# Extra TensorE matmuls ahead of the attention column scores, on a bf16 view of the expert weights

A Trainium2 kernel in raw Bass, reviewed for correctness before it was run.

## The reference

~~~python
import numpy as np
import jax
import jax.numpy as jnp
def _softmax(x, axis=-1):
    return jax.nn.softmax(x, axis=axis)
def _gelu(x):
    return jax.nn.gelu(x, approximate=True)
def _silu(x):
    return jax.nn.silu(x)
def _sigmoid(x):
    return jax.nn.sigmoid(x)
def _layernorm(x, axis=-1, eps=1e-05):
    m = jnp.mean(x, axis=axis, keepdims=True)
    v = jnp.var(x, axis=axis, keepdims=True)
    return (x - m) / jnp.sqrt(v + eps)
def _scatter_add(tgt, idx, src, axis=0):
    return tgt.at[idx].add(src)
def _segment_sum(src, seg, n):
    return jax.ops.segment_sum(src, seg, n)
kernel_name = 'mk_seq_preln_d1_jaxref_r8_b267dd'
def setup_inputs(seed: int=0):
    np.random.seed(seed)
    _w = jnp.asarray
    def _L0_attn_setup():
        import jax, jax.numpy as jnp
        import numpy as np
        def _lru_forward(u, nu_log, theta_log, gamma_log, B_re, B_im, C_re, C_im, D):
            Lambda_mod = jnp.exp(-jnp.exp(nu_log))
            theta = jnp.exp(theta_log)
            Lam = Lambda_mod * jnp.cos(theta) + 1j * (Lambda_mod * jnp.sin(theta))
            gamma = jnp.exp(gamma_log)
            Bc = B_re + 1j * B_im
            Cc = C_re + 1j * C_im
            Bu = jnp.einsum('blh,nh->bln', u.astype(jnp.complex64), Bc) * gamma
            a = jnp.broadcast_to(Lam, Bu.shape)
            def combine(e1, e2):
                a1, b1 = e1
                a2, b2 = e2
                return (a1 * a2, a2 * b1 + b2)
            _, x = jax.lax.associative_scan(combine, (a, Bu), axis=1)
            y = jnp.einsum('bln,on->blo', x, Cc).real + jnp.einsum('blh,oh->blo', u, D)
            return y
        key = jax.random.key(seed)
        ks = jax.random.split(key, 9)
        Bb, L, H, N = (8, 256, 128, 64)
        rmin, rmax, max_phase = (0.0, 1.0, 6.283)
        u = jax.random.normal(ks[0], (Bb, L, H), jnp.float32)
        u1 = jax.random.uniform(ks[1], (N,), jnp.float32, 0.0001, 1.0)
        nu_log = jnp.log(-0.5 * jnp.log(u1 * (rmax + rmin) * (rmax - rmin) + rmin ** 2))
        u2 = jax.random.uniform(ks[2], (N,), jnp.float32, 0.0001, 1.0)
        theta_log = jnp.log(max_phase * u2)
        Lambda_mod = jnp.exp(-jnp.exp(nu_log))
        gamma_log = jnp.log(jnp.sqrt(1.0 - Lambda_mod ** 2))
        B_re = jax.random.normal(ks[3], (N, H), jnp.float32) / np.float32(np.sqrt(2 * H))
        B_im = jax.random.normal(ks[4], (N, H), jnp.float32) / np.float32(np.sqrt(2 * H))
        C_re = jax.random.normal(ks[5], (H, N), jnp.float32) / np.float32(np.sqrt(N))
        C_im = jax.random.normal(ks[6], (H, N), jnp.float32) / np.float32(np.sqrt(N))
        D = jax.random.normal(ks[7], (H, H), jnp.float32) / np.float32(np.sqrt(H))
        return dict(u=u, nu_log=nu_log, theta_log=theta_log, gamma_log=gamma_log, B_re=B_re, B_im=B_im, C_re=C_re, C_im=C_im, D=D)
    _L0_attn_in = _L0_attn_setup()
    def _L0_ffn_setup():
        import jax, jax.numpy as jnp
        import numpy as np
        EPS = 1e-05
        TOP_K = 2
        def _rmsnorm(x, w):
            xf = x.astype(jnp.float32)
            rms = jax.lax.rsqrt(jnp.mean(xf * xf, axis=-1, keepdims=True) + EPS)
            return (xf * rms).astype(x.dtype) * w
        def _attention(x, wq, wk, wv, wo, num_heads=16):
            B, S, H = x.shape
            D = H // num_heads
            q = (x @ wq.T).reshape(B, S, num_heads, D)
            k = (x @ wk.T).reshape(B, S, num_heads, D)
            v = (x @ wv.T).reshape(B, S, num_heads, D)
            scale = 1.0 / jnp.sqrt(jnp.float32(D)).astype(x.dtype)
            scores = jnp.einsum('bqhd,bkhd->bhqk', q, k) * scale
            probs = jax.nn.softmax(scores, axis=-1)
            out = jnp.einsum('bhqk,bkhd->bqhd', probs, v).reshape(B, S, H)
            return out @ wo.T
        def _moe(x, gate_w, w1, w2, w3):
            B, S, H = x.shape
            xf = x.reshape(-1, H)
            logits = xf @ gate_w.T
            rw, sel = jax.lax.top_k(logits, TOP_K)
            rw = jax.nn.softmax(rw.astype(jnp.float32), axis=-1).astype(x.dtype)
            E = gate_w.shape[0]
            out = jnp.zeros_like(xf)
            for e in range(E):
                we = jnp.sum(jnp.where(sel == e, rw, 0.0), axis=-1)
                h = jax.nn.silu(xf @ w1[e].T) * (xf @ w3[e].T)
                out = out + h @ w2[e].T * we[:, None]
            return out.reshape(B, S, H)
        key = jax.random.key(seed)
        ks = jax.random.split(key, 10)
        H, I, E, NH = (128, 256, 8, 16)
        B, S = (2, 256)
        s = 0.02
        return {'x': jax.random.normal(ks[0], (B, S, H), jnp.float32), 'ln1_w': jnp.ones((H,), jnp.float32), 'ln2_w': jnp.ones((H,), jnp.float32), 'wq': jax.random.normal(ks[1], (H, H), jnp.float32) * s, 'wk': jax.random.normal(ks[2], (H, H), jnp.float32) * s, 'wv': jax.random.normal(ks[3], (H, H), jnp.float32) * s, 'wo': jax.random.normal(ks[4], (H, H), jnp.float32) * s, 'gate_w': jax.random.normal(ks[5], (E, H), jnp.float32) * s, 'w1': jax.random.normal(ks[6], (E, I, H), jnp.float32) * s, 'w2': jax.random.normal(ks[7], (E, H, I), jnp.float32) * s, 'w3': jax.random.normal(ks[8], (E, I, H), jnp.float32) * s}
    _L0_ffn_in = _L0_ffn_setup()
    _d = {'L0_attn_u': _L0_attn_in['u'], 'L0_attn_nu_log': _L0_attn_in['nu_log'], 'L0_attn_theta_log': _L0_attn_in['theta_log'], 'L0_attn_gamma_log': _L0_attn_in['gamma_log'], 'L0_attn_B_re': _L0_attn_in['B_re'], 'L0_attn_B_im': _L0_attn_in['B_im'], 'L0_attn_C_re': _L0_attn_in['C_re'], 'L0_attn_C_im': _L0_attn_in['C_im'], 'L0_attn_D': _L0_attn_in['D'], 'L0_ffn_ln1_w': _L0_ffn_in['ln1_w'], 'L0_ffn_ln2_w': _L0_ffn_in['ln2_w'], 'L0_ffn_wq': _L0_ffn_in['wq'], 'L0_ffn_wk': _L0_ffn_in['wk'], 'L0_ffn_wv': _L0_ffn_in['wv'], 'L0_ffn_wo': _L0_ffn_in['wo'], 'L0_ffn_gate_w': _L0_ffn_in['gate_w'], 'L0_ffn_w1': _L0_ffn_in['w1'], 'L0_ffn_w2': _L0_ffn_in['w2'], 'L0_ffn_w3': _L0_ffn_in['w3']}
    _x0 = _d['L0_attn_u']
    _d['L0_attn_u'] = jax.random.normal(jax.random.fold_in(jax.random.key(seed), 1), (4, 1024, 128), dtype=_x0.dtype)
    del _x0
    return _d
def reference(L0_attn_u, L0_attn_nu_log, L0_attn_theta_log, L0_attn_gamma_log, L0_attn_B_re, L0_attn_B_im, L0_attn_C_re, L0_attn_C_im, L0_attn_D, L0_ffn_ln1_w, L0_ffn_ln2_w, L0_ffn_wq, L0_ffn_wk, L0_ffn_wv, L0_ffn_wo, L0_ffn_gate_w, L0_ffn_w1, L0_ffn_w2, L0_ffn_w3):
    def _L0_attn_ref(u, nu_log, theta_log, gamma_log, B_re, B_im, C_re, C_im, D):
        import jax, jax.numpy as jnp
        import numpy as np
        def _lru_forward(u, nu_log, theta_log, gamma_log, B_re, B_im, C_re, C_im, D):
            Lambda_mod = jnp.exp(-jnp.exp(nu_log))
            theta = jnp.exp(theta_log)
            Lam = Lambda_mod * jnp.cos(theta) + 1j * (Lambda_mod * jnp.sin(theta))
            gamma = jnp.exp(gamma_log)
            Bc = B_re + 1j * B_im
            Cc = C_re + 1j * C_im
            Bu = jnp.einsum('blh,nh->bln', u.astype(jnp.complex64), Bc) * gamma
            a = jnp.broadcast_to(Lam, Bu.shape)
            def combine(e1, e2):
                a1, b1 = e1
                a2, b2 = e2
                return (a1 * a2, a2 * b1 + b2)
            _, x = jax.lax.associative_scan(combine, (a, Bu), axis=1)
            y = jnp.einsum('bln,on->blo', x, Cc).real + jnp.einsum('blh,oh->blo', u, D)
            return y
        return _lru_forward(u, nu_log, theta_log, gamma_log, B_re, B_im, C_re, C_im, D)
    def _L0_ffn_ref(x, ln1_w, ln2_w, wq, wk, wv, wo, gate_w, w1, w2, w3):
        import jax, jax.numpy as jnp
        import numpy as np
        EPS = 1e-05
        TOP_K = 2
        def _rmsnorm(x, w):
            xf = x.astype(jnp.float32)
            rms = jax.lax.rsqrt(jnp.mean(xf * xf, axis=-1, keepdims=True) + EPS)
            return (xf * rms).astype(x.dtype) * w
        def _attention(x, wq, wk, wv, wo, num_heads=16):
            B, S, H = x.shape
            D = H // num_heads
            q = (x @ wq.T).reshape(B, S, num_heads, D)
            k = (x @ wk.T).reshape(B, S, num_heads, D)
            v = (x @ wv.T).reshape(B, S, num_heads, D)
            scale = 1.0 / jnp.sqrt(jnp.float32(D)).astype(x.dtype)
            scores = jnp.einsum('bqhd,bkhd->bhqk', q, k) * scale
            probs = jax.nn.softmax(scores, axis=-1)
            out = jnp.einsum('bhqk,bkhd->bqhd', probs, v).reshape(B, S, H)
            return out @ wo.T
        def _moe(x, gate_w, w1, w2, w3):
            B, S, H = x.shape
            xf = x.reshape(-1, H)
            logits = xf @ gate_w.T
            rw, sel = jax.lax.top_k(logits, TOP_K)
            rw = jax.nn.softmax(rw.astype(jnp.float32), axis=-1).astype(x.dtype)
            E = gate_w.shape[0]
            out = jnp.zeros_like(xf)
            for e in range(E):
                we = jnp.sum(jnp.where(sel == e, rw, 0.0), axis=-1)
                h = jax.nn.silu(xf @ w1[e].T) * (xf @ w3[e].T)
                out = out + h @ w2[e].T * we[:, None]
            return out.reshape(B, S, H)
        h = x + _attention(_rmsnorm(x, ln1_w), wq, wk, wv, wo)
        h = h + _moe(_rmsnorm(h, ln2_w), gate_w, w1, w2, w3)
        return h
    x = L0_attn_u
    x = x + _L0_attn_ref(_layernorm(x, axis=-1), L0_attn_nu_log, L0_attn_theta_log, L0_attn_gamma_log, L0_attn_B_re, L0_attn_B_im, L0_attn_C_re, L0_attn_C_im, L0_attn_D)
    x = x + _L0_ffn_ref(_layernorm(x, axis=-1), L0_ffn_ln1_w, L0_ffn_ln2_w, L0_ffn_wq, L0_ffn_wk, L0_ffn_wv, L0_ffn_wo, L0_ffn_gate_w, L0_ffn_w1, L0_ffn_w2, L0_ffn_w3)
    return x
_drawn_inputs = setup_inputs
def setup_inputs(seed=0):
    import zlib
    import numpy as np
    out = dict(_drawn_inputs(seed))
    spreads = {'L0_ffn_ln1_w': (1.0, 0.6), 'L0_ffn_ln2_w': (1.0, 0.6)}
    factors = {'L0_ffn_wq': 8.0,
     'L0_ffn_wk': 8.0,
     'L0_ffn_wv': 8.0,
     'L0_ffn_wo': 8.0,
     'L0_ffn_gate_w': 8.0,
     'L0_ffn_w1': 8.0,
     'L0_ffn_w2': 8.0,
     'L0_ffn_w3': 8.0}
    for name, (base, spread) in spreads.items():
        noise = np.random.default_rng([zlib.crc32(name.encode()), seed]).standard_normal(out[name].shape)
        drawn = base * np.exp(spread * noise) if base else spread * noise
        out[name] = jnp.asarray(drawn.astype(out[name].dtype))
    for name, factor in factors.items():
        out[name] = (out[name] * factor).astype(out[name].dtype)
    return out
~~~

## The kernel before

This version passed the check below.

Parts that the change does not touch are left out, as marked.

~~~python
from contextlib import ExitStack
import numpy as np
import concourse.bass as bass
from concourse import mybir
F32 = mybir.dt.float32
BF16 = mybir.dt.bfloat16
F32R = mybir.dt.float32r
I32 = mybir.dt.int32
U32 = mybir.dt.uint32
ALU = mybir.AluOpType
ACT = mybir.ActivationFunctionType
AX_X = mybir.AxisListType.X
P = 128
B, L, H = 4, 1024, 128
NS = 64
NH, HD = 16, 8
NE, INTER = 8, 256
TILES = L // P
HQ = 4
NQ = NH // HQ
QUADS = B * NQ
HALF = 512
PARTS = 3
PAIRED = 6
CROSS = PAIRED * HD
Q_PLACES = (slice(0, 3), slice(3, 5), slice(5, 6))
K_PLACES = (slice(1, 6, 2), slice(2, 5, 2), slice(0, 1))
TWO_ONES = float(np.array([0x3F803F80], np.uint32).view(np.float32)[0])
ROWS = CROSS + PARTS
ODD = 64
VW = 32
BLOCKS = B * L // HALF
EARLY = BLOCKS - 2
CAP_A, CAP_B = EARLY * HALF, 2 * HALF
TILES_A, TILES_B = 56, 24
TILES_T = TILES_A + TILES_B
RW = H + 4
SPARE = 2 * B * L
YR = 8
ROWS_A, ROWS_B = (NE - 1) * CAP_A + TILES_A * P, (NE - 1) * CAP_B + TILES_B * P
BIG = 3.0e38
IC = INTER // P
EPS = 1e-5
ROUND = 1.5 * 2.0 ** 23
TWO_PI = (6.28125, 0.0019350051879882812, 3.0199159819567e-07)
# ... lines 46 to 56 left out
def build_program(nc, x, nu2, theta2, gamma_row, b_pack, b_swap, c_re_t, c_im_t, d_t, ln1, ln2,
# ... lines 58 to 60 left out
    with ctx:
        def sb(name, shape, dt=F32):
            return ctx.enter_context(nc.sbuf_tensor(name, shape, dt))
        def sem(name):
            return ctx.enter_context(nc.semaphore(name))
        q_parts = nc.dram_tensor("q_parts", [QUADS * CROSS, HQ * L], BF16).ap()
        k_parts = nc.dram_tensor("k_parts", [QUADS * CROSS, HQ * L], BF16).ap()
        by_token = nc.dram_tensor("by_token", [SPARE + ROWS_A + ROWS_B, H], F32).ap()
        ps = ctx.enter_context(nc.psum_tensor("ps", [P, 8, 512], F32))
        by_expert_rows = nc.dram_tensor("by_expert_rows", [ROWS_A + ROWS_B, RW], F32).ap()
        ws = sb("ws", [P, 4, L])
        wk4 = sb("wk4", [P, 4, L])
        vall = sb("vall", [P, QUADS, TILES, HQ * HD])
        w13 = sb("w13", [P, 2, NE, INTER])
        xacc = sb("xacc", [P, B * TILES, H])
        zres = sb("zres", [P, B * TILES, H])
        att = sb("att", [P, QUADS, TILES, HQ * HD])
        wB = sb("wB", [P, 2, P])
        wC = sb("wC", [P, 2, H])
        wD = sb("wD", [P, H])
        wq = sb("wq", [P, H])
        wk = sb("wk", [P, H])
        wv = sb("wv", [P, H])
        wo = sb("wo", [P, H])
        wgate = sb("wgate", [P, NE])
        w2 = sb("w2", [P, NE, IC, H])
        gam = sb("gam", [P, P])
        ln1c = sb("ln1c", [P, 1])
        ln2c = sb("ln2c", [P, 1])
        ident = sb("ident", [P, P])
        nu = sb("nu", [P, 1])
        th = sb("th", [P, 1])
        lam = sb("lam", [P, 1])
        trig = sb("trig", [P, 16])
        tables = att[:, :, :, :].rearrange("p n t c -> p (n t c)")
        cos_t, sin_t = tables[:, 0:L], tables[:, L:2 * L]
        sgn_sin = tables[:, 2 * L:3 * L]
        u_nat, u_T, a_nat, a_T = (ws[:, i, :] for i in range(4))
        bu_back, state_back, x_cos, x_sin = (wk4[:, i, :] for i in range(4))
        st6 = sb("st6", [P, B * TILES, 6])
        mvx = sb("mvx", [P, B * TILES, 2])
        rx = sb("rx", [P, 3, B * TILES])
        mv = sb("mv", [P, TILES, 2])
        small = sb("small", [P, 8, 16])
        front_raw = sb("front_raw", [P, 5 * L])
        qk3 = front_raw[:, 0:PARTS * L].bitcast(BF16).rearrange("p (w a l) -> p w a l", w=2, a=PARTS)
        rest = front_raw[:, PARTS * L:(PARTS + 2) * L].rearrange("p (w l) -> p w l", w=2)
        prob = sb("prob", [P, 8, HALF])
        packs = sb("packs", [P, 4 * L])
        kpack = packs[:, 0:2 * L].bitcast(BF16).rearrange("p (s a l) -> p s a l", s=2, a=HQ // 2)
        qpack = packs[:, 2 * L:4 * L].bitcast(BF16).rearrange("p (s h a q) -> p s h a q", s=2, h=2, a=HQ // 2)
        kpack_f = packs[:, 0:2 * L]
        qpack_f = packs[:, 2 * L:4 * L].rearrange("p (s n) -> p s n", s=2)
        vpad = sb("vpad", [P, 2, TILES, HQ, VW])
        smax = sb("smax", [P, 2, 2, HQ // 2, 4, 2])
        nmax = sb("nmax", [P, 2, HQ // 2, 4])
        mpart = sb("mpart", [P, 2, PARTS, HQ // 2, 4], BF16)
        mrest = sb("mrest", [P, 2, HQ // 2, 4])
        mtr = sb("mtr", [HQ * 4 * PARTS, P], BF16)
        ident16 = sb("ident16", [P, P], BF16)
        oT = sb("oT", [P, HALF])
        rden = sb("rden", [P, 4 * HQ])
        tri = sb("tri", [P, P])
        ones = sb("ones", [P, P])
        earlier = sb("earlier", [P, NE * NE])
        iota8 = sb("iota8", [P, NE])
        lane = sb("lane", [P, 1])
        iota_t = sb("iota_t", [P, TILES_A])
        ebase = sb("ebase", [P, 2, NE])
        run = sb("run", [P, 5, NE])
        ranks = sb("ranks", [P, 2, 4, NE])
        logit = sb("logit", [P, 4, NE])
        pick = sb("pick", [P, 2, 4, NE])
        work = sb("work", [P, 2, 4, NE])
        hot = sb("hot", [P, 4, NE])
        gap = sb("gap", [P, 4])
        weigh = sb("weigh", [P, 2, 4])
        power = sb("power", [P, 4])
        tanh = sb("tanh", [P, 4])
        slot_f = sb("slot_f", [P, 2, 4])
        slots = sb("slots", [P, 2, 2, 4], I32)
        token = sb("token", [P, 4])
        share = sb("share", [P, 2, B * TILES])
        counts = sb("counts", [P, 3, NE])
        late_run = sb("late_run", [P, 9, NE])
        front = front_raw[:, 0:4 * L]
        a_stage, a_T3, a_out, h_sq = (front[:, i * HALF:(i + 1) * HALF] for i in range(4))
        h_rows = front[:, 4 * HALF:4 * HALF + 4 * RW].rearrange("p (k c) -> p k c", k=4)
        h_T = front[:, 4 * HALF + 4 * RW:5 * HALF + 4 * RW]
        sorted_rows = vall[:, :, :, :].rearrange("p n t c -> p (n t c)")
        x_nat = sorted_rows[:, 0:12 * RW].rearrange("p (g k c) -> p g k c", g=3, k=4)
        y_nat = wk4[:, :, :].rearrange("p a (b n) -> p (a b) n", n=HALF)
        LAST = 12 * RW
        h_last = sorted_rows[:, LAST:LAST + 4 * RW].rearrange("p (k c) -> p k c", k=4)
        top = sorted_rows[:, LAST + 4 * RW:LAST + 4 * RW + 32].rearrange("p (k e) -> p k e", k=4)
        topi = sorted_rows[:, LAST + 4 * RW + 32:LAST + 4 * RW + 64].bitcast(U32).rearrange("p (k e) -> p k e", k=4)
        topf = sorted_rows[:, LAST + 4 * RW + 64:LAST + 4 * RW + 72].rearrange("p (s k) -> p s k", s=2)
        same = sorted_rows[:, LAST + 4 * RW + 72:LAST + 4 * RW + 84].rearrange("p (g k) -> p g k", g=3)
        dest = sorted_rows[:, LAST + 4 * RW + 96:LAST + 4 * RW + 96 + TILES_T].bitcast(I32).rearrange("p (g k) -> p g k", k=4)
        y_two = packs[:, :].rearrange("p (t s h) -> p t s h", t=16, s=2)
        past = front[:, 5 * HALF + 4 * RW:5 * HALF + 4 * RW + TILES_A * NE].rearrange("p (n e) -> p n e", e=NE)
        skipped = h_sq[:, 0:TILES_A * NE].rearrange("p (n e) -> p n e", e=NE)
        place_f = front[:, 7 * HALF:7 * HALF + 4 * TILES_A].rearrange("p (k n) -> p k n", k=4)
        row_of = front[:, 7 * HALF + 4 * TILES_A:7 * HALF + 4 * TILES_A + TILES_T]
        table = front[:, 8 * HALF - 2 * TILES_T:8 * HALF].bitcast(I32).rearrange("p (k n) -> p k n", k=2)
        x_T = ws[:, 0, :].rearrange("p (g n) -> p g n", g=2)
        flat13 = w13[:, :, :, :].rearrange("p j e c -> p (j e c)")
        flat_ws = ws[:, :, :].rearrange("p i l -> p (i l)")
        gact = flat_ws[:, L:L + 2 * INTER].rearrange("p (b n) -> p b n", b=2)
# ... lines 170 to 221 left out
        stored = sem("stored")
        def bank(i, n=1):
            return ps[:, i:i + n, :].rearrange("p a n -> p (a n)")
        def loop(eng, first, end):
            return nc.Fori(first, end, engines=bass.OrderedEngineSet([eng.engine]), hint_back_edge=True)
        block = ctx.enter_context(nc.Block())
        UNITS = 2 * TILES * HQ
        JOB = UNITS // 2
        PAIRS = UNITS // 2
        RING = 8
        START = 3
        TURN = 5
        LEAD = 24
        PACK = 16 * 12
        ROW_ITEMS = PAIRS + 2
        COL_ITEMS = UNITS + 2
        ROW_SKEW = LEAD - 1
        PV_BANK = 7
        def row_pos(g, i, opening=False):
            return ROW_SKEW + 2 * g + i + (1 if g >= 3 or opening else 0) + (1 if g >= 11 else 0)
        O_LATE, O_OWN = ROW_SKEW + 6, ROW_SKEW + 23
        def pair_pos(p, opening=False):
            if p < LEAD:
                return p if opening else row_pos(4 + p // 2, p % 2) - ROW_ITEMS
            return row_pos((p - LEAD) // 2, (p - LEAD) % 2, opening and p < PAIRS - 2)
        FRONT_AT_GROUP = {0: (4, 7, 9, 5, 3, 5, 9), 1: (6, 7, 9, 7, 3, 5, 9), 2: (8, 7, 9, 9, 3, 5, 9),
                          3: (10, 7, 9, 11, 3, 5, 9), 4: (12, 7, 9, 13, 1, 3, 8), 5: (13, 9, 11, 14, 1, 3, 8)}
        EXTRA = [{} for _ in range(QUADS)]
# ... lines 250 to 261 left out
        ITEMS = [UNITS + sum(map(len, EXTRA[q].values())) for q in range(QUADS)]
        def col_pos(v, q):
            return 1 + sum(ITEMS[:q]) + v + sum(len(names) for g, names in EXTRA[q].items() if g < v // HQ)
        def item_pos(name, q):
            for g, names in EXTRA[q].items():
# ... lines 267 to 269 left out
        ALL_COLS = col_pos(UNITS - 1, QUADS - 1) + 1
        LAST_ROWS = (QUADS - 1) * ROW_ITEMS
        O_LAST = LAST_ROWS + pair_pos(PAIRS - 1) + 1
        FINAL_BANK = 6
        G0, J0 = 6, 10
        def row_banks(pos):
            return 2 * (pos % 2)
        def col_bank(pos):
            return 4 + pos % 3
        X_BANK, FRONT_BANK, UP_BANK, Y_BANK = 0, 1, 2, 6
        def up_bank(j):
# ... lines 281 to 283 left out
        FINAL_USER = J0 + 1
        GROUPS_A, GROUPS = TILES_A // 4, TILES_T // 4
        LATE = {J0 + j: item for j, item in {
            1: ("turn_a", 6), 3: ("project", 6), 5: ("turn_a", 7), 7: ("project", 7), 11: ("turn_h", 6),
            13: ("logits", 6), 15: ("turn_h", 7), 18: ("ranks", 6), 20: ("logits", 7), 25: ("ranks", 7)}.items()}
        LATE_POS = {item: n for n, item in enumerate(LATE.values())}
        COMBINE = 67
        scale = float(np.float32(1.0) / np.sqrt(np.float32(HD)))
        @block.sync
        def _(sp):
            for b in range(B):
                sp.dma_start(xacc[:, b * TILES:(b + 1) * TILES, :],
                             x[b].rearrange("(t p) h -> p t h", p=P)).then_inc(x_in[b], 16)
            for dst, src in ((w13[:, 0], w1_t), (w13[:, 1], w3_t), (w2[:, :], w2_t)):
                sp.dma_start(dst, src).then_inc(wl_in, 16)
            sp.wait_ge(zeros, 3)
            FILL = (ROWS_A + ROWS_B) // (16 * P)
# ... lines 301 to 305 left out
            def save_parts(b):
                for part, ready in enumerate((hi_ready, mid_ready, third_ready)):
                    for w, (dram, places) in enumerate(((q_parts, Q_PLACES), (k_parts, K_PLACES))):
                        sp.wait_ge(ready, b * 2 + (w + 1))
                        copies = len(range(PAIRED)[places[part]])
                        for j in range(NQ):
                            rows = dram[bass.ds(b * (NQ * CROSS) + j * CROSS, CROSS), :].rearrange(
                                "(s d) (h l) -> (d h) s l", s=PAIRED, h=HQ)
                            sp.dma_start(rows[:, places[part], :],
                                         qk3[32 * j:32 * j + 32, w, part, :].unsqueeze(1)
# ... lines 316 to 323 left out
            def load_q(n, slot, half):
                for par in range(2):
                    for first, last, r in ((0, 32, par * ODD), (32, CROSS, par * ODD + 32 + PARTS)):
                        sp.dma_start(
                            qpack[r:r + last - first, slot, half, :, :],
                            q_parts[bass.ds(n * CROSS + first, last - first), :]
                            .rearrange("r (a b l) -> r a b l", b=2, l=L)[:, :, par, half * HALF:(half + 1) * HALF]
                        ).then_inc(pack_in[slot], 16)
            def place_maxima(slot, half):
# ... lines 333 to 337 left out
            BATCH_PARTS = 16 * 2 * PARTS * NQ
# ... lines 339 to 376 left out
            def load_y(t):
                if t >= 4:
                    sp.wait_ge(added, 4 * (t - 3))
                sp.dma_start(y_two[:, t % 4 * 4:t % 4 * 4 + 4, :, :],
                             by_token[t * 2 * HALF:(t + 1) * 2 * HALF, :]
                             .rearrange("(k p s) h -> p k s h", k=4, s=2)).then_inc(y_in[t % 4], 16)
            def store(t):
                sp.wait_ge(added, 4 * t + 4)
                sp.dma_start(out[t * HALF:(t + 1) * HALF, :].rearrange("(t p) h -> p t h", p=P),
                             xacc[:, t * 4:t * 4 + 4, :]).then_inc(stored, 16)
            for r in range(2):
# ... lines 388 to 415 left out
        def _(gp):
# ... lines 417 to 459 left out
            def fill_values(n, slot):
                gp.tensor_copy(vpad[:, slot, :, :, 0:HD],
                               vall[:, bass.ds(n, 1), :, :].rearrange("p a t (h d) -> p (a t) h d", h=HQ)
                               ).then_inc(vpad_in, 1)
            def normalise(dst, src, mean, rstd, n, done, by):
# ... lines 465 to 569 left out
            def place_tokens(t, ranks_saved):
# ... lines 571 to 591 left out
                gp.sem_inc(passed, 1)
                step(gp.tensor_scalar(token[:, :], token[:, :], float(2 * HALF), None, ALU.add))
                gp.sem_inc(passed, 1)
            def scatter(t, n):
# ... lines 596 to 692 left out
            for j in range(J0 - 3, TILES_T):
# ... lines 694 to 703 left out
                gp.wait_ge(y_saved, j + 1)
                for _ in range(2 if j % 3 == 2 or waiting and waiting[0][0] == EARLY + 1 else 1):
                    if waiting:
                        scatter(*waiting.pop(0))
# ... lines 708 to 712 left out
        def _(act):
# ... lines 714 to 734 left out
            act.wait_ge(consts, 13)
            act.activation(ident16[:, :], ident[:, :], ACT.Copy).then_inc(ident_ready, 1)
            act.mul(wC[NS:P, 0, :], wC[NS:P, 0, :], -1.0).then_inc(b_scaled, 1)
            act.mul(wC[:, 1, :], wC[:, 1, :], -1.0).then_inc(b_scaled, 1)
            def save_u(b):
                act.wait_ge(u_turned, b + 1)
                act.activation(u_T, bank(0, 2), ACT.Copy).then_inc(uT_saved, 1)
            steps = [0]
            def normalise(dst, src, t0, negative_mean, rstd, done):
# ... lines 744 to 761 left out
            def act_batch(b, has_next, first=False):
                if has_next:
                    save_u(b + 1)
                act.wait_ge(a_turned, b + 1)
                act.activation(a_T, bank(0, 2), ACT.Copy, scale=ln1c[:, 0:1]).then_inc(aT_saved, 1)
                if not first:
                    act.wait_ge(parts_out, b * (16 * 2 * PARTS * NQ))
                for w in range(2):
                    act.wait_ge(qk_done, b * 2 + (w + 1))
                    act.activation(qk3[:, w, 0, :], bank(2 + 2 * w, 2), ACT.Copy,
                                   scale=(scale, 1.0)[w]).then_inc(hi_ready, 1)
                if b + 2 < B:
# ... lines 774 to 792 left out
            def col_copy(name, q, k):
                pos = item_pos(name, q)
                act.wait_ge(col_full, pos + 1)
                src = ps[:, col_bank(pos), :]
                if name in ("m_own", "m_next"):
                    ins = act.activation(mtr[:, :], src[0:HQ * 4 * PARTS, 0:P], ACT.Copy)
                elif name == "turn_a":
                    ins = act.activation(a_T3, src, ACT.Copy)
# ... lines 801 to 811 left out
            def save_o(units, half):
                act.wait_ge(pv_done, units + ((half + 1) * JOB + RING))
                act.activation(oT[:, :], bank(PV_BANK), ACT.Copy).then_inc(o_saved, 1)
            def shares(k):
                act.wait_ge(f_gap, k + 1)
                act.activation(tanh[:, :], gap[:, :], ACT.Tanh, scale=0.5).then_inc(f_tanh, 1)
            def exp_group(g, q):
                for v in range(4 * g, 4 * g + 4):
                    pos = col_pos(v, q)
                    act.wait_ge(col_full, pos + 1)
                    act.wait_ge(pv_done, UNITS * q + v + 1)
                    act.activation(prob[:, v % RING, :], bank(col_bank(pos)), ACT.Exp).then_inc(col_free, 1)
                if g == 8:
                    save_o(UNITS * q, 0)
# ... lines 826 to 829 left out
            def save_x(group):
                act.wait_ge(x_turned, group + 1)
                if group >= 2:
                    act.wait_ge(up_done, 4 * (group - 1))
                act.activation(x_T[:, group % 2, :], bank(X_BANK), ACT.Copy, scale=ln2c[:, 0:1]).then_inc(x_saved, 1)
            def act_quad(q):
                for g in range(START, 16):
                    exp_group(g, q)
                    if q == QUADS - 1 and g == G0 - 1:
                        save_x(0)
                    if q == QUADS - 1 and g >= G0:
                        j = g - G0
                        gate(j)
# ... lines 843 to 860 left out
            act.wait_ge(col_full, 1)
            act.activation(mtr[:, :], ps[0:HQ * 4 * PARTS, col_bank(0), 0:P], ACT.Copy).then_inc(col_free, 1)
            act.wait_ge(zero_out, 16 * 4)
            for g in range(START):
# ... lines 865 to 867 left out
            def save_y(j):
                group = j // 4
                act.wait_ge(down_done, j + 1)
                if group >= YR and j % 4 == 0:
                    act.wait_ge(y_out[group % YR], 16 * 4 * (group // YR))
                act.activation(y_nat[:, group % YR, j % 4 * H:(j % 4 + 1) * H],
                               ps[:, y_bank(j), 0:H], ACT.Copy).then_inc(y_saved, 1)
            def late_copy(name, t):
                act.wait_ge(fr_full, LATE_POS[name, t] + 1)
                src = bank(FRONT_BANK)
                if name == "turn_a":
                    ins = act.activation(a_T3, src, ACT.Copy)
# ... lines 880 to 886 left out
            for j in range(J0, TILES_T):
                gate(j)
                if j >= J0 + 2:
                    save_y(j - 2)
                if j % 4 == 2 and j + 2 < TILES_T:
                    save_x(j // 4 + 1)
                if j in LATE and LATE[j][0] != "project":
                    late_copy(*LATE[j])
                    if LATE[j][0] == "ranks":
# ... lines 896 to 899 left out
        def _(dve):
# ... lines 901 to 972 left out
            def states(step, b):
                dve.wait_ge(bu_done, b + 1)
                dve.tensor_tensor(bu_back, bank(2, 2), cos_t[:, :], ALU.mult)
                step(dve.tensor_tensor(state_back, bank(4, 2), sgn_sin[:, :], ALU.mult))
                dve.sem_inc(bu_read, 1)
                step(dve.tensor_tensor(bu_back, bu_back, state_back, ALU.add))
                step(dve.tensor_tensor_scan(state_back, lam[:, 0:1].to_broadcast([P, L]), bu_back, 0.0, ALU.mult, ALU.add))
                for half in range(2):
                    c = slice(half * HALF, (half + 1) * HALF)
                    dve.tensor_tensor(x_cos[:, c], state_back[:, c], cos_t[:, c], ALU.mult).then_inc(z_ready, 1)
                    dve.tensor_tensor(x_sin[:, c], state_back[:, c], sin_t[:, c], ALU.mult).then_inc(z_ready, 1)
            def norm_a(step, b):
                for half in range(2):
                    dve.wait_ge(y_done, 2 * b + half + 1)
                    xb = xacc[:, b * TILES + half * 4:b * TILES + half * 4 + 4, :].rearrange("p t h -> p (t h)")
                    step(dve.tensor_tensor(xb, bank(6 + half), xb, ALU.add))
                    for t in range(half * 4, half * 4 + 4):
                        ins = dve.bn_stats(st6[:, t, :], tile(xacc, b, t))
# ... lines 991 to 1005 left out
            def split_qk(b):
                for w in range(2):
                    dve.wait_ge(hi_ready, b * 2 + (w + 1))
                    dve.scalar_tensor_tensor(rest[:, w, :], bank(2 + 2 * w, 2), (scale, 1.0)[w],
                                             qk3[:, w, 0, :], ALU.mult, ALU.subtract).then_inc(lo_ready, 1)
            def maxima(p0, p1, base, opening=False):
                for p in range(p0, p1):
                    pos = pair_pos(p, opening)
                    half, pair, qt, kh = p // 16, p % 16 // 8, p % 8 // 2, p % 2
                    first = (6 - 2 * (p % 2)) if opening and p < 16 else row_banks(pos)
                    dve.wait_ge(row_full, base + (pos + 1))
                    dve.tensor_reduce(smax[:, half, :, pair, qt, kh], ps[:, first:first + 2, :], AX_X,
                                      ALU.max).then_inc(row_free, 1)
# ... lines 1019 to 1044 left out
            def finish_o(quad, half, full, o_bank, before):
                dve.wait_ge(row_full, full)
                o = bank(o_bank).rearrange("p (g c) -> p g c", c=VW)
                dve.reciprocal(rden[:, :], o[:, :, HD]).then_inc(dve_self, 1)
                dve.wait_ge(dve_self, before + 1)
                dve.tensor_tensor(
                    att[:, bass.ds(quad, 1), half * 4:half * 4 + 4, :].rearrange("p a t (h d) -> p (a t h) d", h=HQ),
                    o[:, :, 0:HD], rden[:, :].unsqueeze(2).to_broadcast([P, 4 * HQ, HD]), ALU.mult).then_inc(row_free, 1)
            PER_QUAD = 10
            maxima(0, 16, 0, opening=True)
# ... lines 1055 to 1101 left out
            def copy_weights(j):
# ... lines 1103 to 1107 left out
                dve.tensor_copy(w_tile[:, j % 3, :].rearrange("p (n c) -> p n c", n=2),
                                w13[:, :, bass.ds(here[j], 1), :].rearrange("p n a c -> p n (a c)")
                                ).then_inc(w_copied, 1)
            def find_dest(group, before):
# ... lines 1112 to 1131 left out
            def late_front(t):
# ... lines 1133 to 1136 left out
                dve.wait_ge(fr_full, LATE_POS["project", t] + 1)
                step(dve.tensor_tensor(h, bank(FRONT_BANK).rearrange("p (k c) -> p k c", k=4), h, ALU.add))
                dve.sem_inc(fr_free, 1)
                dve.sem_inc(late_sum, 1)
# ... lines 1141 to 1193 left out
                dve.tensor_copy(slots[:, t % 2, :, :], slot_f[:, :, :])
                dve.tensor_scalar(rows[:, :, H], token[:, :], float(2 * HALF * (t - EARLY)), None, ALU.add)
                dve.tensor_copy(rows[:, :, H + 1], slot_f[:, 1, :]).then_inc(late_placed, 1)
                yield
# ... lines 1198 to 1222 left out
            FRONT_AT = {t: [J0 + j for j in places] for t, places in {
# ... lines 1224 to 1234 left out
            for j in range(TILES_T):
# ... lines 1236 to 1246 left out
                if 2 <= j < J0:
                    save_early_y(j - 2)
                if j % 4 == 1 and j + 3 < TILES_T:
                    find_dest(j // 4 + 1, start + count[0])
                    count[0] += 2
# ... lines 1252 to 1264 left out
        def _(pe):
# ... lines 1266 to 1270 left out
            def first_half(b, first=False):
                pe.wait_ge(u_ready, b * TILES + TILES)
                for t in range(TILES):
                    ins = pe.transpose(bank(0, 2)[:, t * P:(t + 1) * P], u_nat[:, t * H:(t + 1) * H], ident[:, :])
                ins.then_inc(u_turned, 1)
                pe.wait_ge(uT_saved, b + 1)
                if not first:
                    pe.wait_ge(lo_ready, b * 2)
                for i in range(2):
                    for half in range(2):
                        ins = pe.matmul(bank(2 + 2 * i + half), wB[:, i, :], u_T[:, half * 512:(half + 1) * 512],
                                        start=True, stop=True)
                ins.then_inc(bu_done, 1)
            def product_y(b):
                for t in range(TILES):
                    if t % 4 == 0:
                        pe.wait_ge(z_ready, b * 4 + t // 2 + 2)
                    c = slice(t * P, (t + 1) * P)
                    o = bank(6, 2)[:, c]
                    for k, (lhs, rhs) in enumerate(((x_cos, wC[:, 0, :]), (x_sin, wC[:, 1, :]), (u_T, wD[:, :]))):
                        ins = pe.matmul(o, lhs[:, c], rhs, start=(k == 0 and t % 4 == 0), stop=(k == 2),
                                        skip_group_check=True)
                    if t % 4 == 3:
                        ins.then_inc(y_done, 1)
            def score_rows(p, slot, base, opening=False):
                pos = pair_pos(p, opening)
                half, pair, qt, kh = p // 16, p % 16 // 8, p % 8 // 2, p % 2
                first = (6 - 2 * (p % 2)) if opening and p < 16 else row_banks(pos)
                if not opening or p >= 2:
                    pe.wait_ge(row_free, base + (pos - 1))
                for par in range(2):
                    r = par * ODD
                    ins = pe.matmul(bank(first + par), qpack[r:r + ROWS, slot, half, pair, qt * P:(qt + 1) * P],
                                    kpack[r:r + ROWS, slot, pair, kh * HALF:(kh + 1) * HALF], start=True, stop=True)
                ins.then_inc(row_full, 1)
            def second_half(b, has_next):
                if has_next:
                    first_half(b + 1)
                pe.wait_ge(a_ready, b * TILES + TILES)
                for t in range(TILES):
                    ins = pe.transpose(bank(0, 2)[:, t * P:(t + 1) * P], a_nat[:, t * H:(t + 1) * H], ident[:, :])
                ins.then_inc(a_turned, 1)
                pe.wait_ge(aT_saved, b + 1)
                if has_next:
                    pe.wait_ge(bu_read, b + 2)
                for i, w in enumerate((wq, wk)):
                    for half in range(2):
                        ins = pe.matmul(bank(2 + 2 * i + half), w[:, :], a_T[:, half * 512:(half + 1) * 512],
                                        start=True, stop=True)
                    ins.then_inc(qk_done, 1)
                if has_next:
                    product_y(b + 1)
                for t in range(TILES):
                    c = slice(t * P, (t + 1) * P)
                    ins = pe.matmul(bank(0, 2)[:, c], a_T[:, c], wv[:, :], start=(t % 4 == 0), stop=True,
                                    skip_group_check=True)
                ins.then_inc(v_done, 1)
                if has_next:
                    pe.wait_ge(v_saved, b + 1)
            first_half(0, first=True)
            product_y(0)
            for b in range(B - 1):
                second_half(b, True)
            second_half(B - 1, False)
            def free_col(pos):
                if pos >= 3:
                    pe.wait_ge(col_free, pos - 2)
            def score_cols(v0, v1, q):
                for v in range(v0, v1):
                    half, kt, head = v // JOB, v % JOB // HQ, v % HQ
                    pos = col_pos(v, q)
                    r = head % 2 * ODD
                    slot = q % 2
                    free_col(pos)
                    pe.matmul(bank(col_bank(pos)), kpack[r:r + ROWS, slot, head // 2, kt * P:(kt + 1) * P],
                              qpack[r:r + ROWS, slot, half, head // 2, :],
                              start=True, stop=True).then_inc(col_full, 1)
            def weigh_values(g, q):
                pe.wait_ge(col_free, col_pos(4 * g + 3, q) + 1)
                for head in range(HQ):
                    v = 4 * g + head
                    kt = g % TILES
                    pe.matmul(ps[32 * head:32 * head + VW, PV_BANK, :], vpad[:, q % 2, kt, head, :],
                              prob[:, v % RING, :],
                              start=(kt == 0), stop=(kt == TILES - 1), skip_group_check=True).then_inc(pv_done, 1)
            def turn_maxima(job, pos):
                pe.wait_ge(m_split, job + 1)
                free_col(pos)
                pe.matmul(ps[0:HQ * 4 * PARTS, col_bank(pos), 0:P],
                          mpart[:, :, :, :, :].rearrange("p a b c t -> p (a b c t)"),
                          ident16[:, :], start=True, stop=True).then_inc(col_full, 1)
            def front_item(name, t, out, late=False):
                if name == "turn_a":
                    pe.wait_ge(att_st, t * NQ + NQ)
                    for k in range(4):
                        ins = pe.transpose(out[:, k * P:(k + 1) * P], a_stage[:, k * P:(k + 1) * P], ident[:, :])
                elif name == "project":
                    for k in range(4):
                        ins = pe.matmul(out[:, k * H:(k + 1) * H], a_T3[:, k * P:(k + 1) * P], wo[:, :],
                                        start=(k == 0), stop=True, skip_group_check=True)
                elif name == "turn_h":
                    if late:
                        pe.wait_ge(late_norm, t - EARLY + 1)
                    else:
                        pe.wait_ge(f_norm, t + 1)
                    for k in range(4):
                        ins = pe.transpose(out[:, k * P:(k + 1) * P], rows_for(t)[:, k, 0:P], ident[:, :])
                elif name == "logits":
                    if not late:
                        pe.matmul(out[:, HALF // 2:HALF], ident[:, :], flat13[:, 0:HALF // 2],
                                  start=True, stop=True, skip_group_check=True)
                    for k in range(4):
                        ins = pe.matmul(out[:, k * NE:(k + 1) * NE], h_T[:, k * P:(k + 1) * P], wgate[:, :],
                                        start=(k == 0), stop=True, skip_group_check=True)
                else:
                    pe.wait_ge(f_hot, t + 1)
                    for n, square in enumerate((tri, ones)):
                        if name in ("ranks", ("prefix", "totals")[n]):
                            c = 4 * NE * n if name == "ranks" else 0
                            ins = pe.matmul(out[:, c:c + 4 * NE], square[:, :],
                                            hot[:, :, :].rearrange("p t e -> p (t e)"),
                                            start=(c == 0), stop=True, skip_group_check=True)
                return ins
            def col_item(name, t, q):
                pos = item_pos(name, q)
                free_col(pos)
                if name == "project":
                    pe.wait_ge(col_free, item_pos("turn_a", q) + 1)
                if name == "logits":
                    pe.wait_ge(col_free, item_pos("turn_h", q) + 1)
                front_item(name, t, bank(col_bank(pos))).then_inc(col_full, 1)
            def turn_o(job, row_item, o_bank):
                pe.wait_ge(o_saved, job + 1)
# ... lines 1404 to 1455 left out
            def late_item(name, t):
                if LATE_POS[name, t]:
                    pe.wait_ge(fr_free, LATE_POS[name, t])
                front_item(name, t, bank(FRONT_BANK), late=True).then_inc(fr_full, 1)
            def group(g, q, opening=False):
                i, slot = q // 2, q % 2
# ... lines 1462 to 1464 left out
                if g % 8 == 0:
                    pe.wait_ge(m_placed, 32 * job + 32 * (g // 8 + 1))
                if has_next and g == 4:
                    pe.wait_ge(pack_in[1 - slot], PACK * (i + slot + 1))
                    pe.wait_ge(q_clear, 2 * q + 4)
# ... lines 1470 to 1482 left out
                else:
                    if g == 1:
                        pe.wait_ge(vpad_in, q + 1)
                    if g % 8 == 1 and not (opening and g == 1):
                        pe.wait_ge(o_saved, job + g // 8)
                    weigh_values(g - 1, q)
                if g == 2 and not opening:
                    turn_o(job - 1, lines + O_LATE, row_banks(O_LATE))
                if g == 10:
# ... lines 1492 to 1513 left out
            for _ in range(4):
                pe.matmul(bank(PV_BANK), ident[:, :], flat13[:, 0:HALF], start=True, stop=True)
            expert = []
            def pe_tile(j):
                up(j)
                if j >= 2 and j not in (J0, J0 + 1):
                    down(j - 2, expert[j - 2])
                if j % 4 == 2 and j + 2 < TILES_T:
                    turn_x(j // 4 + 1)
                    if j + 2 == TILES_A:
# ... lines 1524 to 1527 left out
            for q in range(QUADS):
                for g in range(16):
                    group(g, q, opening=q == 0 and g < START)
                    if q + 1 == QUADS and g == G0 - 1:
                        pe.wait_ge(f_tab, 3)
                        pe.wait_ge(row_free, O_LAST)
                        turn_x(0)
                        expert.extend(experts_of(0))
                    if q + 1 == QUADS and g >= G0:
                        pe_tile(g - G0)
            weigh_values(15, QUADS - 1)
# ... lines 1539 to 1545 left out
_OUT = ((B * L, H), "float32")
def kernel(**inputs):
# ... lines 1548 to 1550 left out
    flat = np.ascontiguousarray
    by_quad = lambda w: flat(w.reshape(NQ, HQ, HD, H).transpose(0, 2, 1, 3).reshape(H, H).T)
    arrays = {
        "x": flat(g["u"]),
# ... lines 1555 to 1567 left out
    args = [nc.dram_tensor(n, a.shape, mybir.dt.from_np(a.dtype), kind="ExternalInput").ap() for n, a in arrays.items()]
    args.append(nc.dram_tensor("out", _OUT[0], mybir.dt.from_np(np.dtype(_OUT[1])), kind="ExternalOutput").ap())
# ... lines 1570 to 1573 left out
~~~

## The change

The change keeps the TensorE array busy through the attention quads so that its clock stays at the full rate. For every group of four column-score units, except in the last quad, it issues one more bf16 matmul of 512 columns into the PSUM bank that the next score matmul is about to fill. The operands are already resident: `ident16` is stationary, and a bf16 view of the first 256 fp32 columns of `w13` is moving. The product is never used, because the score matmul that follows starts its own group and overwrites the whole bank.

~~~diff
--- before.py
+++ after.py
@@ -108,8 +108,9 @@
         prob = sb("prob", [P, 8, HALF])
         packs = sb("packs", [P, 4 * L])
         kpack = packs[:, 0:2 * L].bitcast(BF16).rearrange("p (s a l) -> p s a l", s=2, a=HQ // 2)
         qpack = packs[:, 2 * L:4 * L].bitcast(BF16).rearrange("p (s h a q) -> p s h a q", s=2, h=2, a=HQ // 2)
+        any_cols = w13[:, :, :, :].rearrange("p j e c -> p (j e c)")[:, 0:HALF // 2].bitcast(BF16)
         kpack_f = packs[:, 0:2 * L]
         qpack_f = packs[:, 2 * L:4 * L].rearrange("p (s n) -> p s n", s=2)
         vpad = sb("vpad", [P, 2, TILES, HQ, VW])
         smax = sb("smax", [P, 2, 2, HQ // 2, 4, 2])
@@ -1341,8 +1342,10 @@
                     pos = col_pos(v, q)
                     r = head % 2 * ODD
                     slot = q % 2
                     free_col(pos)
+                    if v % HQ == 0 and q + 1 < QUADS:
+                        pe.matmul(bank(col_bank(pos)), ident16[:, :], any_cols, start=True, stop=True)
                     pe.matmul(bank(col_bank(pos)), kpack[r:r + ROWS, slot, head // 2, kt * P:(kt + 1) * P],
                               qpack[r:r + ROWS, slot, half, head // 2, :],
                               start=True, stop=True).then_inc(col_full, 1)
             def weigh_values(g, q):
~~~

## The check

The check is the build for the chip, then a run in the instruction-level simulator with its race detector on. The run must end, and the outputs must be finite and agree with the reference within bounds. The ways it can end:

A. it passes
B. a data race: two accesses to the same memory (SBUF, PSUM or DRAM) that nothing orders, a PSUM bank conflict among them
C. a semaphore race: a wait that different increments can meet, or an increment or clear that is not ordered with a wait and can change what the wait sees
D. deadlock or hang: instructions wait on each other for ever, whether the build finds the cycle, the simulator stops, or the run times out
E. NaN or inf turns up in an output or on the way
F. wrong values: finite, but they differ from the reference by more than the check allows
G. a read of memory that was never written or still holds another tile's data, or an access out of bounds
H. the build refuses the kernel: no space, an operand or instruction that the hardware rules do not allow, or a check of the builder such as low-precision accumulation
I. the chip stops the program with an error

## The review, before the run

**Bank ownership.** The added matmul writes `bank(col_bank(pos))` after `free_col(pos)`, which waits `col_free >= pos - 2` from `pos` 3 on. With three column banks (`4 + pos % 3`), that is, from `pos` 3 on, the release of position `pos - 3`, the bank's previous tenant. There ScalarE has therefore finished reading before the extra write. The real matmul follows on the same queue, and matmuls complete in order. `col_full` rises only on the real one, so ScalarE cannot read between the two. Safe.

**Overwrite.** The score matmul has 128 stationary columns (`kt * P:(kt + 1) * P`) and 512 moving columns. It covers all 128 partitions and the whole 2 KiB bank. With `start=True` it clears the bits and overwrites, so nothing of the extra product reaches `prob`. The old kernel already writes `PV_BANK` four times in a row with `start=True, stop=True`, so repeated closed groups are accepted. Final values should be unchanged.

**Semaphores.** The extra instruction has no `then_inc`. There are 16 per quad over 15 quads, 240 in all, and `col_full`, `col_free` and `pv_done` keep their counts. `col_pos` is untouched. No new wait exists, so no new cycle arises.

**Ordering of operands.** `w13` arrives by DMA counted on `wl_in`. Before the quad loop, PE already reads `flat13[:, 0:HALF]`, a superset of the new view, and that version passed the race detector. In the code shown, `w13` is only read after the load. `ident16` is written once by ScalarE, and `turn_maxima` on PE uses it in the existing flow. A race looks unlikely, though the lines holding the waits are left out.

**Shapes and dtypes.** `[:, 0:HALF // 2].bitcast(BF16)` gives 128 x 512 bf16. Both operands are bf16 and the output is one fp32 bank. The build should accept it.

**Numerics of the extra operand.** This is the place that deserves the least trust. The bitcast does not convert; it cuts each fp32 weight into two 16-bit patterns. The high half is a truncated weight and is harmless. The low half is the bottom 16 mantissa bits, effectively random for a normal draw multiplied by 0.02 and then 8.

A bf16 is inf or NaN when its eight exponent bits are all ones, which happens for about 1 in 256 random patterns. The view holds 128 x 256 = 32768 low halves, so about 128 of them are inf or NaN. Almost all of those are NaN.

The identity does not confine them. Each output column sums over 128 partitions, and 0 x NaN and 0 x inf are NaN. One bad element fills its whole column. A low-half column has about 0.5 bad elements, so roughly 39% of the 256 such columns, about 100 of the 512, become NaN on all partitions.

The existing warm-up matmuls do not have this problem: they read `flat13` as fp32 against the fp32 `ident`, so their products are ordinary weights.

The NaN would appear at the first extra matmul, `v = 0` of quad 0. It is overwritten before ScalarE reads it, so the output would be finite. The outcome turns on whether the simulator rejects a non-finite value in an operand or result on the way. A simulator that marks unwritten memory with NaN plausibly inspects intermediate values, not just the output. If it looks only at the output, the version passes.

**Chances.** A 0.32, B 0.03, C 0.01, D 0.01, E 0.58, F 0.01, G 0.02, H 0.02, I 0.00.

Forecast: E.

## The result

The version produced NaN or inf.

~~~text
NonfiniteError: w13 has 116 nan elements, 0.177001953125%
~~~

## The repair

A later version passed the same check. Against the failing version:

~~~diff
--- before.py
+++ after.py
@@ -103,19 +103,18 @@
         mv = sb("mv", [P, TILES, 2])
         small = sb("small", [P, 8, 16])
         front_raw = sb("front_raw", [P, 5 * L])
         qk3 = front_raw[:, 0:PARTS * L].bitcast(BF16).rearrange("p (w a l) -> p w a l", w=2, a=PARTS)
         rest = front_raw[:, PARTS * L:(PARTS + 2) * L].rearrange("p (w l) -> p w l", w=2)
         prob = sb("prob", [P, 8, HALF])
         packs = sb("packs", [P, 4 * L])
         kpack = packs[:, 0:2 * L].bitcast(BF16).rearrange("p (s a l) -> p s a l", s=2, a=HQ // 2)
         qpack = packs[:, 2 * L:4 * L].bitcast(BF16).rearrange("p (s h a q) -> p s h a q", s=2, h=2, a=HQ // 2)
-        any_cols = w13[:, :, :, :].rearrange("p j e c -> p (j e c)")[:, 0:HALF // 2].bitcast(BF16)
         kpack_f = packs[:, 0:2 * L]
         qpack_f = packs[:, 2 * L:4 * L].rearrange("p (s n) -> p s n", s=2)
         vpad = sb("vpad", [P, 2, TILES, HQ, VW])
         smax = sb("smax", [P, 2, 2, HQ // 2, 4, 2])
         nmax = sb("nmax", [P, 2, HQ // 2, 4])
         mpart = sb("mpart", [P, 2, PARTS, HQ // 2, 4], BF16)
         mrest = sb("mrest", [P, 2, HQ // 2, 4])
         mtr = sb("mtr", [HQ * 4 * PARTS, P], BF16)
         ident16 = sb("ident16", [P, P], BF16)
@@ -1338,19 +1337,20 @@
                     pe.wait_ge(col_free, pos - 2)
             def score_cols(v0, v1, q):
                 for v in range(v0, v1):
                     half, kt, head = v // JOB, v % JOB // HQ, v % HQ
                     pos = col_pos(v, q)
                     r = head % 2 * ODD
                     slot = q % 2
                     free_col(pos)
                     if v % HQ == 0 and q + 1 < QUADS:
-                        pe.matmul(bank(col_bank(pos)), ident16[:, :], any_cols, start=True, stop=True)
+                        pe.matmul(bank(col_bank(pos)), ident16[:, :],
+                                  ident16[:, :].unsqueeze(1).to_broadcast([P, HALF // P, P]), start=True, stop=True)
                     pe.matmul(bank(col_bank(pos)), kpack[r:r + ROWS, slot, head // 2, kt * P:(kt + 1) * P],
                               qpack[r:r + ROWS, slot, half, head // 2, :],
                               start=True, stop=True).then_inc(col_full, 1)
             def weigh_values(g, q):
                 pe.wait_ge(col_free, col_pos(4 * g + 3, q) + 1)
                 for head in range(HQ):
                     v = 4 * g + head
                     kt = g % TILES
                     pe.matmul(ps[32 * head:32 * head + VW, PV_BANK, :], vpad[:, q % 2, kt, head, :],
~~~

## Which parts matter

Each of these was run through the same check:

- only the part of the repair at lines 1347 to 1347 (from `pe.matmul(bank(col_bank(pos)), ident16[:, :], any_cols, start=True, st`) of the failing version: passed the check

## Why

The fault is the operand built by the new line `any_cols = w13[:, :, :, :].rearrange("p j e c -> p (j e c)")[:, 0:HALF // 2].bitcast(BF16)`. It is used in `pe.matmul(bank(col_bank(pos)), ident16[:, :], any_cols, start=True, stop=True)`.

`w13` holds fp32 weights. `bitcast(BF16)` converts nothing: it reads each 4-byte word as two 2-byte numbers. The upper half of a word is the weight cut short, which is finite. The lower half is the last 16 mantissa bits, and their pattern has no numeric meaning.

A bf16 pattern is NaN or inf when its eight exponent bits are all ones. For bits that behave as random, that is 1 pattern in 256. Of those, 1 in 128 has a zero mantissa and is inf; the rest are NaN. The weights are normal draws times 0.02, then times 8.0, and the last factor only moves the exponent, so the low bits stay random.

The view has 128 x 512 = 65536 elements, half of them low halves. 32768 / 256 = 128 bad patterns, about 127 of them NaN. The tool counted 116 NaN, and 116 / 65536 is exactly 0.177001953125 %. So the message counts over this bf16 view, and the number is as expected from chance.

The message names `w13`, the moving operand, and not the PSUM tensor or an output. The check therefore objected to the values that the matmul read. Any use of `any_cols` has these values, so the first extra matmul to run, in the first quad, is enough. That the next score matmul would overwrite the bank plays no part.

The earlier warm-up `pe.matmul(bank(PV_BANK), ident[:, :], flat13[:, 0:HALF], start=True, stop=True)` reads the same words as fp32, and so reads ordinary weights. The version before passed with it.

The repair replaces the moving operand with `ident16[:, :].unsqueeze(1).to_broadcast([P, HALF // P, P])`. It has 4 x 128 = 512 columns, all 0 or 1, in real bf16. The product is finite as well, since it is four copies of the identity. The run of parts decides: the changed operand at line 1347 alone passed. Deleting the definition of `any_cols` is tidying, because a view that no instruction reads does nothing.

This is a cure of the cause, not a silencing. The non-finite numbers no longer enter the array, while the extra matmul keeps its place, its width and its bank.

The evidence does not settle whether the failing version would have given right outputs with the check for non-finite operands off. The code says it would, because the score matmul with `start=True` covers the whole bank before `col_full` rises. This was not run. Nor is it shown whether the extra matmuls gain any time.

## On a chip

Probably no harm to the outputs: the Trainium skill's page "PSUM — Partial Sum Buffer" says that a first matmul of a group overwrites its output elements, and in the code the score matmul rewrites the whole bank before `col_full` rises. That is a reading of the page and the code; no run on a chip is shown. On this evidence only the checker objects.

## The review in hindsight

The review was right. The deciding step was "The bitcast does not convert; it cuts each fp32 weight into two 16-bit patterns", followed by the count of "about 128 of them are inf or NaN"; the tool found 116 NaN in the view's 65536 elements, half of which are those low halves. It also saw that the bank is overwritten and did not let that close the question.

It left open whether the simulator would object to "a non-finite value in an operand or result on the way". The message settles this: it names the operand `w13`. The calculation of about 100 NaN columns in the product was sound but was not needed for the failure.

## What to carry to other kernels

When a matmul is added only to occupy the array, its operands must still be finite numbers: the simulator refused a NaN that was read as an operand, under the operand's name. A bitcast from fp32 to bf16 turns the low mantissa bits into numbers of their own, and where those bits are as good as random, about 1 in 256 of those is NaN or inf. Take a filler operand from data that already has the wanted dtype, such as a bf16 identity repeated by broadcast, and check that it is finite and written before the matmul reads it.
